# A change to a kernel

A Trainium2 kernel in raw Bass for eight cores. Each change is traced through the code before it is run; then its result is given, and at the end why.

## The inputs

From the reference program:

~~~python
kernel_name = 'mk_sandwich_d1_jaxref_1024_47e4a7'
def setup_inputs(seed: int = 0):
    np.random.seed(seed)
    _w = jnp.asarray
    def _L0_attn_setup():
        import jax, jax.numpy as jnp
        import numpy as np
        DIM = 1024
        HEADS = 16
        DIM_HEAD = 64
        B, S = (4, 2048)
        key = jax.random.key(seed)
        ks = jax.random.split(key, 6)
        sd = 1.0 / np.sqrt(DIM)
        return {'latents': jax.random.normal(ks[0], (B, S, DIM), dtype=jnp.float32), 'ln_gamma': jnp.ones((DIM,), dtype=jnp.float32), 'ln_beta': jnp.zeros((DIM,), dtype=jnp.float32), 'Wq': jax.random.normal(ks[1], (DIM, HEADS * DIM_HEAD), dtype=jnp.float32) * sd, 'Wk': jax.random.normal(ks[2], (DIM, HEADS * DIM_HEAD), dtype=jnp.float32) * sd, 'Wv': jax.random.normal(ks[3], (DIM, HEADS * DIM_HEAD), dtype=jnp.float32) * sd, 'Wo': jax.random.normal(ks[4], (HEADS * DIM_HEAD, DIM), dtype=jnp.float32) * sd}
    _L0_attn_in = _L0_attn_setup()
    def _L0_ffn_setup():
        import jax, jax.numpy as jnp
        import numpy as np
        DIM = 1024
        def _reference_tuple_inner(x, W_r, W_k, W_v, mu_r, mu_k):
            B, T, C = x.shape
            x_prev = jnp.concatenate([jnp.zeros((B, 1, C), x.dtype), x[:, :-1, :]], axis=1)
            xr = mu_r * x + (1.0 - mu_r) * x_prev
            xk = mu_k * x + (1.0 - mu_k) * x_prev
            r = jax.nn.sigmoid(jnp.einsum('btc,dc->btd', xr, W_r))
            k = jnp.einsum('btc,dc->btd', xk, W_k)
            k_act = jnp.square(jax.nn.relu(k))
            out = r * jnp.einsum('btc,dc->btd', k_act, W_v)
            new_state = x[:, -1, :]
            return (out, new_state)
        key = jax.random.key(seed)
        ks = jax.random.split(key, 6)
        B, T, C = (8, 2048, DIM)
        x = jax.random.normal(ks[0], (B, T, C), dtype=jnp.float32)
        s = 1.0 / np.sqrt(C)
        W_r = jax.random.uniform(ks[1], (C, C), jnp.float32, -s, s)
        W_k = jax.random.uniform(ks[2], (C, C), jnp.float32, -s, s)
        W_v = jax.random.uniform(ks[3], (C, C), jnp.float32, -s, s)
        mu_r = jax.random.uniform(ks[4], (C,), jnp.float32)
        mu_k = jax.random.uniform(ks[5], (C,), jnp.float32)
        return {'x': x, 'W_r': W_r, 'W_k': W_k, 'W_v': W_v, 'mu_r': mu_r, 'mu_k': mu_k}
    _L0_ffn_in = _L0_ffn_setup()
    _d = {
        "L0_attn_latents": _L0_attn_in["latents"],
        "L0_attn_ln_gamma": _L0_attn_in["ln_gamma"],
        "L0_attn_ln_beta": _L0_attn_in["ln_beta"],
        "L0_attn_Wq": _L0_attn_in["Wq"],
        "L0_attn_Wk": _L0_attn_in["Wk"],
        "L0_attn_Wv": _L0_attn_in["Wv"],
        "L0_attn_Wo": _L0_attn_in["Wo"],
        "L0_ffn_W_r": _L0_ffn_in["W_r"],
        "L0_ffn_W_k": _L0_ffn_in["W_k"],
        "L0_ffn_W_v": _L0_ffn_in["W_v"],
        "L0_ffn_mu_r": _L0_ffn_in["mu_r"],
        "L0_ffn_mu_k": _L0_ffn_in["mu_k"],
    }
    _x0 = _d["L0_attn_latents"]
    _d["L0_attn_latents"] = jax.random.normal(jax.random.fold_in(jax.random.key(seed), 1), (8, 4096, 1024), dtype=_x0.dtype)
    del _x0
    return _d
~~~

## The kernel

This version passes the check below. Parts that the changes do not touch are left out, as marked.

~~~python
import numpy as np
import concourse.bass as bass
import concourse.mybir as mybir
from concourse.bass_utils import run_bass_kernel_spmd
F32 = mybir.dt.float32
BF16 = mybir.dt.bfloat16
U8 = mybir.dt.uint8
AF = mybir.ActivationFunctionType
ALU = mybir.AluOpType
AX = mybir.AxisListType
EPS = 1e-5
S, D = 4096, 1024
CT = D // 128
NT = S // 128
NCH = S // 512
NP = 8
P1 = 2
PA = 4
P2 = NP - P1
NITEM = NP * 16
NB = NITEM * 8
NU = NITEM * 16
SC = 3
EB = 6
XR = 8
VLAG = 2
FB = 6
ATT_END = 8 * P1 * 16
NC = 9
TILE0 = [4 * c for c in range(8)] + [30]
NTILE = [4] * 7 + [2, 2]
MAIN_END = NB + 8
def tok(c):
    return 128 * NTILE[c]
def tile(c, t):
    return TILE0[c] + t
def chunk_end(c):
    return 52 if c == 0 else P1 * 16 + P2 * (TILE0[c] + NTILE[c]) // 2
def item_of(i):
    if i < P1 * 16:
        return i // 16, i % 16
    j = i - P1 * 16
    if j < 16:
        return P1 + j % 8 // 2, 2 * (j // 8) + j % 2
    if j < 24:
        return P1 + PA + j % 4 // 2, 2 * ((j - 16) // 4) + j % 2
    if j >= 14 * P2:
        return P1 + (j - 14 * P2) % P2, 14 + (j - 14 * P2) // P2
    return P1 + (j % (2 * P2)) // 2, 2 * (j // (2 * P2)) + j % 2
TAIL_BANKS = 6
LAG_O = 13
def make_groups():
    seq = []
    m = 2 * NCH
    pend = None
    def project(p, ch, is_q):
        nonlocal m, pend
        seq.append(("kq", p, ch, is_q, m))
        if pend is not None:
            seq.append(("nrm", pend))
        pend = m // 4 if m % 4 == 3 else None
        m += 1
    def finish(f):
        nonlocal pend
        seq.append(("nrm", pend))
        seq.append(("fin", f))
        pend = None
    for ch in range(NCH):
        for is_q in (0, 1):
            project(1, ch, is_q)
    finish(1)
    for f, p0, p1, v in ((2, P1, P1 + PA, "va"), (3, P1 + PA, NP, "vb")):
        for ch in range(NCH):
            for p in range(p0, p1):
                project(p, ch, 0)
            seq += [(v, ch, it) for it in range(4)]
        for ch in range(2):
            for p in range(p0, p1):
                project(p, ch, 1)
        finish(f)
    for f in range(4, 7):
        for ch in (2 * f - 6, 2 * f - 5):
            for p in range(P1, NP):
                project(p, ch, 1)
        finish(f)
    def tiles(kind, c):
        return [(kind, c, t, ec) for t in range(NTILE[c]) for ec in range(2)]
    def turns(c):
        return [("x", c, n) for n in range(4)]
    def keys(c):
        return [("k", c, f) for f in range(8)]
    seq += tiles("o", 0) + tiles("o", 1) + tiles("r", 0) + [("gap", 0, n) for n in range(6)]
    for c in range(1, 8):
        if c > 1:
            seq += tiles("o", c)
        v = tiles("v", c - 1)
        seq += keys(c - 1) + (v if c < 7 else v[:4] + turns(7) + v[4:])
        if c < 7:
            seq += tiles("r", c)
    seq += tiles("o", 8) + tiles("r", 7) + keys(7) + turns(8) + tiles("v", 7)
    seq += keys(8) + tiles("r", 8) + tiles("v", 8)
    g = 0
    b = FB
    flip = 0
    late = False
    groups, slots = [], {}
    for grp in seq:
        kind = grp[0]
        if kind == "o" and grp[2:] == (0, 0):
            b = max(b, 8 * chunk_end(grp[1]) + LAG_O)
        if kind == "vb":
            parts = (8,)
        elif kind == "r":
            parts = (4, 4)
        elif kind in ("k", "v"):
            parts = (3, 3, 2)
        elif kind in ("nrm", "fin", "x"):
            parts = (1,)
        elif kind == "gap":
            parts = (0,)
        else:
            parts = ((4, 4), (3, 3, 2))[flip]
            flip = 1 - flip
        if late or b + (6 if kind in ("o", "v", "r") else len(parts)) > NB + VLAG:
            late = True
        first = None if late else b
        if not late:
            done = 0
            for n in parts:
                if n:
                    slots.setdefault(b, []).append((g, done, done + n))
                done += n
                b += 1
        groups.append((None if kind == "gap" else g, first, None if late else b - 1) + grp)
        if kind != "gap":
            g += 1
    return groups, slots
GROUPS, SLOTS = make_groups()
REAL = [x for x in GROUPS if x[0] is not None]
KIND_OF = [x[3:] for x in REAL]
G_OF = {x[3:]: x[0] for x in REAL}
TAIL = min(x[0] for x in REAL if x[1] is None)
ENDS = {}
for _x in GROUPS:
    if _x[1] is not None:
        ENDS.setdefault(_x[2], []).append(_x)
LATE = [x for x in GROUPS if x[1] is None]
def bank_of(g):
    return 7 if g < TAIL else (g - TAIL) % TAIL_BANKS
EV_OF = []
_n = {"d": 0, "a": 0}
for _x in REAL:
    _acts = _x[3] in ("o", "k", "x")
    _who = "a" if _x[3] == "r" or (_x[1] is None and _acts) else "d"
    _n[_who] += 1
    EV_OF.append((_who, _n[_who]))
T_OF, T_KIND, T_COUNT = {}, [], []
for _x in REAL:
    if _x[3] in ("o", "v") and _x[6] == 0:
        T_OF[_x[3:6]] = len(T_KIND)
        T_KIND.append(_x[3:6])
        T_COUNT.append(sum(k[0] == _x[3] for k in T_KIND[(len(T_KIND) - 1) % 4::4]))
TH_AT = {}
for _x in REAL:
    if _x[3] == "r" and _x[1] is not None:
        TH_AT.setdefault(2 * _x[2] + 2, []).append(_x)
W_SEQ = []
_busy = [None, None]
_order = [("wo", 0), ("wr", 0)]
for _c in range(1, 7):
    _order += ([("wo", _c)] if _c > 1 else []) + [("wk", _c - 1), ("wv", _c - 1), ("wr", _c)]
for _n, (_name, _wc) in enumerate(_order + [("wk", 6)]):
    W_SEQ.append((_name, _wc, _n % 2, _busy[_n % 2]))
    _end = ("o", 1, 3, 1) if _n == 0 else (_name[1], _wc, NTILE[_wc] - 1, 1)
    _busy[_n % 2] = G_OF[("k", _wc, 7) if _name == "wk" else _end]
W_OF, _wn = {}, [0, 0]
for _name, _wc, _buf, _b in W_SEQ:
    _wn[_buf] += 1
    W_OF[(_name, _wc)] = (_buf, _wn[_buf])
W_TAIL = ("wo", "wv", "wr", "wk")
W_OF[("wo", 1)] = W_OF[("wo", 0)]
for _buf, _name in enumerate(W_TAIL):
    for _wc in (6, 7, 8):
        W_OF.setdefault((_name, _wc), (2 + _buf, 1))
NORM0 = [0, 4, 8, 18, 23, 26, 29, 32]
def norm_range(f):
    return NORM0[f], NORM0[f + 1]
def bias_range(f):
    return ((0, 1), (1, 1), (2, PA), (2 + PA, P2 - PA), (8, P2), (14, P2), (20, P2))[f]
def bias_of(i):
    pair, q = item_of(i)
    return pair if pair < P1 else P1 + P2 * (q // 4) + pair - P1
def fin_of(i):
    pair, q = item_of(i)
    if pair < P1:
        return pair
    return 3 + q // 4 if q >= 4 else 2 if pair < P1 + PA else 3
ITEM_OF_FIN = {}
for _i in range(NITEM):
    ITEM_OF_FIN.setdefault(fin_of(_i), _i)
FIN_AT = {i: f for f, i in ITEM_OF_FIN.items()}
FIN_ALL = ("fin", 6)
Q_N = {(0, ch): ch for ch in range(NCH)}
Q_M = [2 * ch + 1 for ch in range(NCH)]
for _x in REAL:
    if _x[3] == "kq" and _x[6]:
        Q_N[_x[4:6]] = len(Q_M)
        Q_M.append(_x[7])
XS_CH, XS_END, XS_USE = [], [], {}
for _x in REAL:
    if _x[3] in ("kq", "va", "vb") and not (_x[3] == "kq" and _x[4] < P1):
        if not XS_CH or XS_CH[-1] != _x[5 if _x[3] == "kq" else 4]:
            XS_CH.append(_x[5 if _x[3] == "kq" else 4])
            XS_END.append(None)
        XS_END[-1] = _x[0]
        XS_USE[_x[0]] = len(XS_CH) - 1
XS_FIRST = {min(g for g in XS_USE if XS_USE[g] == n): n for n in range(len(XS_CH))}
WQ_AT = [28, 29, 32, 33, 64, 65]
WF_AT = [m for m in range(34, 68) if m not in WQ_AT]
KV_END = G_OF[("vb", NCH - 1, 3)]
COST = {"sq": 0.45, "ksq": 0.45, "os": 1.1, "vs": 1.1, "B": 1.35, "C": 0.8, "C2": 1.4, "D": 0.9,
        "X": 1.75, "Y": 1.75, "Z": 0.3, "E": 1.1}
def pieces(grp):
    kind = grp[3]
    if kind == "kq":
        return [("sq", grp[7], grp[0])]
    if kind == "k":
        return [("ksq", grp[4], grp[5])]
    if kind in ("o", "v"):
        c, t, ec = grp[4:]
        out = [("os" if kind == "o" else "vs", c, t, ec)]
        if ec == 1:
            out += [(stage, c, t) for stage in (("B", "C", "C2", "D") if kind == "o" else ("E",))]
            if kind == "o" and t == NTILE[c] - 1 and c < 7:
                out += [("X", c, k) for k in range(0, CT, 2)]
        return out
    if kind == "r" and grp[4] < 7 and grp[5:] == (NTILE[grp[4]] - 1, 1):
        return [("Y", grp[4], k) for k in range(0, CT, 2)] + [("Z", grp[4], 0)]
    if kind == "x" and grp[5] == 3:
        first, then = ("X", "Y") if grp[4] == 7 else ("Y", "X")
        out = [(stage, grp[4], k) for stage in (first, then) for k in range(0, CT, 2)]
        return out + [("Z", 7, 0)] if grp[4] == 7 else out
    return []
DELAY = {"B": (("os", 1), 2), "C": (("B", None), 0), "C2": (("C", None), 0), "D": (("C2", None), 2),
         "E": (("vs", 1), 2)}
FIRST = {"os": "B", "C": "D", "vs": "E"}
TR_LAG = 5
ON_ACT = ("D", "E")
RANK = {"D": 0, "ksq": 0, "Y": 1, "X": 1, "Z": 1, "os": 2, "B": 2, "C": 2, "C2": 2, "vs": 3, "E": 3}
def plan_pieces():
    plan, mixes, queue, late = [], [], [], {}
    waiting = [x for x in GROUPS if x[1] is None]
    put = {}
    main_end = {x[3:]: x[2] for x in GROUPS}
    def at_batch(what):
        return put.get(what, 4 * NB)
    def may_go(what, b):
        kind, c, k = what[0:3]
        if kind == "X" and c < 7:
            return (c == 0 or at_batch(("Z", c - 1, 0)) <= b and main_end[("k", c - 1, 7)] <= b) and \
                at_batch(("D", c, NTILE[c] - 1)) + TR_LAG + tok(c) * 7 * (k + 2) // 2048 <= b
        if kind == "Z":
            return at_batch(("X", c, CT - 2)) <= b and at_batch(("Y", c, CT - 2)) <= b
        if kind in DELAY:
            (before, ec), delay = DELAY[kind]
            if at_batch((before, c, k) if ec is None else (before, c, k, ec)) + delay > b:
                return False
        i = tile(c, k) - 2
        return kind not in FIRST or i < 0 or any(
            (FIRST[kind], c2, i - TILE0[c2]) in put for c2 in range(NC) if 0 <= i - TILE0[c2] < NTILE[c2])
    def group_may_go(grp, b):
        kind, c, *rest = grp[3:]
        if kind == "o":
            needs = [] if b >= MAIN_END + 3 else [("none", 0, 0)]
        elif kind == "x":
            needs = [("D", c, NTILE[c] - 1)] + ([("Z", 7, 0)] if c == 8 else [("Z", 6, 0)])
        elif kind in ("r", "k"):
            needs = [("X" if kind == "r" else "Y", c, CT - 2)]
        else:
            needs = [("ksq", c, CT - 1)]
        if kind in ("o", "v") and T_OF[(kind, c, rest[0])] >= 4:
            was, c2, t2 = T_KIND[T_OF[(kind, c, rest[0])] - 4]
            needs.append(("D" if was == "o" else "E", c2, t2))
        return all(at_batch(what) < b - 1 for what in needs)
    b = 0
    while b < MAIN_END + 1 or waiting or mixes or queue:
        step = (b - 9) % 8 if 9 <= b < 9 + 8 * NITEM else 7
        room = 1.95 - (0.75, 1.1, 1.05, 1.05, 0.55, 0, 0, 0)[step]
        tail = b > MAIN_END
        here = GROUPS_AT.get(b, [])
        if tail and waiting and group_may_go(waiting[0], b):
            here = [waiting.pop(0)]
            late[here[0][3:]] = b
        now = []
        for grp in here:
            if grp[0] is not None and EV_OF[grp[0]][0] == "d":
                room -= 0.75
            for what in pieces(grp):
                if what[0] in ("sq", "ksq"):
                    now.append(what)
                    put[what] = b
                    room -= 0 if tail and what[0] in ON_ACT else COST[what[0]]
                elif what[0] in ("X", "Y", "Z"):
                    mixes.append(what)
                else:
                    queue.append(what)
        if tail:
            queue = sorted(queue + mixes, key=lambda what: RANK[what[0]])
            mixes = []
        for todo in (mixes, queue):
            skipped = set()
            for what in list(todo):
                cost = COST[what[0]]
                if tail:
                    cost = 0.3 if what[0] in ON_ACT else 1.2 if what[0] in "XY" else cost
                if what[0] in skipped or room < 0.6 * cost:
                    skipped.add(what[0])
                elif may_go(what, b):
                    room -= cost
                    put[what] = b
                    todo.remove(what)
                    now.append(what)
                else:
                    skipped.add(what[0])
        plan.append(now)
        b += 1
        assert b < 2 * NB
    return plan, late
GROUPS_AT = {}
for _x in GROUPS:
    if _x[2] is not None:
        GROUPS_AT.setdefault(_x[2], []).append(_x)
PLAN, LATE_AT = plan_pieces()
PLAN_AT = {what: b for b, now in enumerate(PLAN) for what in now}
ENDS_AT = {x[3:]: LATE_AT.get(x[3:], x[2]) for x in GROUPS}
GROUP_LATE = {LATE_AT[x[3:]]: x for x in LATE}
def on_act(what):
    return what[0] in ON_ACT and PLAN_AT[what] > MAIN_END
ACT_FROM = {kind: min(tile(*what[1:]) for what in PLAN_AT if what[0] == kind and on_act(what))
            for kind in ON_ACT}
def build_nc():
    nc = bass.Bass("TRN2", target_bir_lowering=False)
    x_h = nc.dram_tensor("x", [S, D], F32, kind="ExternalInput").ap()
    w1_h = nc.dram_tensor("w1", [128, CT * 512], F32, kind="ExternalInput").ap()
    w2a_h = nc.dram_tensor("w2a", [128, CT * 256], F32, kind="ExternalInput").ap()
    w2b_h = nc.dram_tensor("w2b", [128, CT * 2304], F32, kind="ExternalInput").ap()
    wf_h = {n: nc.dram_tensor(n, [128, CT * D], F32, kind="ExternalInput").ap()
            for n in ("wo", "wr", "wk", "wv")}
    gam_h = nc.dram_tensor("gamma", [128, CT], F32, kind="ExternalInput").ap()
    bet_h = nc.dram_tensor("beta", [128, CT], F32, kind="ExternalInput").ap()
    mur_h = nc.dram_tensor("mur", [128, CT], F32, kind="ExternalInput").ap()
    muk_h = nc.dram_tensor("muk", [128, CT], F32, kind="ExternalInput").ap()
    out_h = nc.dram_tensor("out", [S, D], F32, kind="ExternalOutput").ap()
    xt_hbm = nc.dram_tensor("xt_h", [NCH * 128, CT * 512], BF16, kind="Internal").ap()
    qt_hbm = nc.dram_tensor("qt_h", [NP * 128, S], BF16, kind="Internal").ap()
    attn_hbm = nc.dram_tensor("attn_h", [D, S], BF16, kind="Internal").ap()
    xn_hbm = nc.dram_tensor("xn_h", [S, D], BF16, kind="Internal").ap()
    wf_hbm = {n: nc.dram_tensor(n + "_b", [128, CT * D], BF16, kind="Internal").ap()
              for n in ("wo", "wr", "wk", "wv")}
    def sem(name):
        return nc.alloc_semaphore(name)
    def sems(name, n):
        return [sem(f"{name}{i}") for i in range(n)]
    d_x = sems("d_x", XR)
    d_w1 = sem("d_w1")
    d_w2a = sem("d_w2a")
    d_w2b = sem("d_w2b")
    d_wq = sems("d_wq", 3)
    d_wc = sem("d_wc")
    d_wb = sem("d_wb")
    d_xt = sem("d_xt")
    d_xs = sems("d_xs", 2)
# ... lines 373 to 428 left out
    fence = nc.alloc_sbuf_tensor("fence", [128, 212800], U8)
    base = 16512
    def at(name, cols, dtype, offset):
        return nc.alloc_sbuf_tensor_at(name, [128, cols], dtype, offset=base + offset)
# ... lines 433 to 438 left out
    w1_sb = at("w1_sb", CT * 512, BF16, 159744)
    wq_sb = [at(f"wq{i}_sb", 2 * D, BF16, o) for i, o in enumerate((155648, 176128, 147456))]
    exp_sb = at("exp_sb", EB * 1024, BF16, 180480)
    xall_sb = at("xall_sb", NCH * CT * 512, BF16, 32768)
# ... lines 443 to 449 left out
    wf_sb = [at(f"wf{i}_sb", CT * D, BF16, o) for i, o in
             enumerate((131072, 147456, 32768, 49152, 65536, 81920))]
    at3b_sb = at("at3b_sb", CT * 512, BF16, 98304)
    xkb_sb = at("xkb_sb", CT * 512, BF16, 106496)
    xnT_sb = at("xnT_sb", CT * 528, BF16, 163840)
    T_sb = [at(f"T{i}_sb", D, F32, o) for i, o in enumerate((172288, 24576, 28672, 176384))]
    o6 = 192768
    os_sb = at("os_sb", 512, F32, o6)
# ... lines 458 to 488 left out
    ps = nc.alloc_psum_tensor("ps", [128, 4096], F32)
# ... lines 490 to 494 left out
    def n_dma(i, k):
        return 16 * (i // k + 1)
    def bank(g, n=512):
        return ps[:, 512 * bank_of(g):512 * bank_of(g) + n]
    def x_chunk(ch, c, n0=0, n=512):
        o = (ch * CT + c) * 512 + n0
        return xall_sb[:, o:o + n]
    def k_at(p, c0, n):
        if p < P1:
            return k1_sb[:, p * S + c0:p * S + c0 + n]
        return k2_sb[:, (p - P1) * S + c0:(p - P1) * S + c0 + n]
    def v_at(p, kt, j):
        if p < P1:
            o = kt * P1 * 128 + p * 128 + 32 * j
            return v1_sb[:, o:o + 32]
        o = kt * P2 * 128 + (p - P1) * 128 + 32 * j
        return v2_sb[:, o:o + 32]
    def mix_k(c):
        return mix_sb if c < 7 else xkb_sb
    def at3(c):
        return at3_sb if c < 8 else at3b_sb
    def wait_emptied(e, g):
        who, n = EV_OF[g]
        e.wait_ge(s_fea if who == "a" else s_fev, n)
    def wait_normed(e, i):
        if i < ACT_FROM["D"]:
            e.wait_ge(s_xn, i + 1)
        else:
            e.wait_ge(s_xna, i + 1 - ACT_FROM["D"])
    def wait_last_norm(e, i):
        if i < ACT_FROM["E"]:
            e.wait_ge(s_n5, i + 1)
        else:
            e.wait_ge(s_n5a, i + 1 - ACT_FROM["E"])
    def wait_t_free(e, n):
        if n >= 4:
            kind, c, t = T_KIND[n - 4]
            if kind == "o":
                wait_normed(e, tile(c, t))
                e.wait_ge(d_x1w[n % 4], 16 * T_COUNT[n - 4])
            else:
                e.wait_ge(d_out[n % 4], 16 * T_COUNT[n - 4])
    def t_half(n, ec):
        return T_sb[n % 4][:, 512 * ec:512 * ec + 512]
    def qst_at(n):
        return qst_sb[:, (n % 3) * 512:(n % 3 + 1) * 512]
    def wait_qst_free(e, n):
        if n >= 3:
            e.wait_ge(d_qs[n % 3], n_dma(n - 3, 3))
            e.wait_ge(s_sq, Q_M[n - 3] + 1)
    def run_sync(e):
# ... lines 546 to 550 left out
        def q_load(i):
            p, q = item_of(i)
            n = Q_N[(p, q // 2)]
            e.wait_ge(d_qs[n % 3], n_dma(n, 3))
            if i >= 6:
                e.wait_ge(s_sct, 16 * (i - 5))
            e.dma_start(out=q_sb[:, (i % 6) * 256:(i % 6 + 1) * 256],
                        in_=qt_hbm[p * 128:(p + 1) * 128, q * 256:q * 256 + 256]
                        ).then_inc(d_q[i % 6], 16)
        def attn_store(i):
            p, q = item_of(i)
            e.wait_ge(s_att, i + 1)
            e.dma_start(out=attn_hbm[p * 128:(p + 1) * 128, q * 256:(q + 1) * 256],
                        in_=attb_sb[:, (i % 2) * 256:(i % 2 + 1) * 256]).then_inc(d_at[i % 2], 16)
        def xs_load(n):
            if n < 2:
                e.wait_ge(s_pv, NT)
            else:
                e.wait_ge(s_fmm, XS_END[n - 2] + 1)
            e.wait_ge(d_xt, 16 * NCH)
            ch = XS_CH[n]
            e.dma_start(out=xs_sb[n % 2][:], in_=xt_hbm[ch * 128:(ch + 1) * 128, :]
                        ).then_inc(d_xs[n % 2], 16)
# ... lines 574 to 587 left out
        def weight_load(b, n, k):
            name, wc, buf, before = W_SEQ[n]
            if k:
                e.wait_ge(s_sct, min(2 * b, NU))
            elif before is None:
                e.wait_ge(s_fmm, (KV_END if n == 0 else G_OF[FIN_ALL]) + 1)
                e.wait_ge(d_wb, 16 * 32)
            else:
                e.wait_ge(s_fmm, before + 1)
            e.dma_start(out=wf_sb[buf][:, k * D:(k + 1) * D],
                        in_=wf_hbm[name][:, k * D:(k + 1) * D]).then_inc(d_wl[buf], 16)
        def tail_weights(k):
            e.wait_ge(s_sct, NU)
            e.wait_ge(s_vs, NB)
            for n in range(CT):
                e.dma_start(out=wf_sb[2 + k][:, n * D:(n + 1) * D],
                            in_=wf_hbm[W_TAIL[k]][:, n * D:(n + 1) * D]).then_inc(d_wl[2 + k], 16)
        def transposes(c):
            for s in range(2):
                e.wait_ge(d_xn[s], 16 * (TILE0[c] + NTILE[c]) // 2)
            if c == 0:
                wait_emptied(e, G_OF[FIN_ALL])
            else:
                e.wait_ge(s_mix, c)
            for k in range(CT):
                t0 = 128 * TILE0[c]
                e.dma_start_transpose(out=xnT_sb[:, k * 528 + 16:k * 528 + 16 + tok(c)],
                                      in_=xn_hbm[t0:t0 + tok(c), k * 128:(k + 1) * 128]
                                      ).then_inc(d_tr[k], 16)
# ... lines 617 to 625 left out
        w_at = {}
        for n, (_, _, _, before) in enumerate(W_SEQ):
            b = ENDS_AT[KIND_OF[KV_END] if n == 0 else FIN_ALL] + 2 if before is None else \
                ENDS_AT[KIND_OF[before]] + 1
# ... lines 630 to 659 left out
        def rstd(i):
            e.wait_ge(s_stat, i + 1)
            sc = rs_sb[:, i % 4:i % 4 + 1]
            if i >= 4:
                e.wait_ge(s_xa, i - 3)
            e.activation(sc, mv_sb[:, 2 * (i % 4) + 1:2 * (i % 4) + 2], AF.Ln, scale=1.0 + EPS,
                         bias=ceps2_c)
            e.drain()
            e.activation(sc, sc, AF.Exp, scale=-0.5).then_inc(s_rstd, 1)
        def turned(ch, c):
            n = ch * CT + c
            if n == 0:
                e.wait_ge(d_wc, 64)
            e.wait_ge(s_tr, n + 1)
            e.activation(x_chunk(ch, c), ps[:, (n % 3) * 512:(n % 3 + 1) * 512], AF.Identity,
                         scale=gcol[:, c:c + 1], bias=bcol[:, c:c + 1]).then_inc(s_tev, 1)
        def key_or_query(ch, r):
            m = 2 * ch + r
            e.wait_ge(s_pq, m + 1)
            src = ps[:, (4 + r) * 512:(5 + r) * 512]
            if r == 0:
                dst = k_at(0, ch * 512, 512)
            else:
                wait_qst_free(e, ch)
                dst = qst_at(ch)
            e.activation(dst, src, AF.Copy).then_inc(s_pqe, 1)
        def value(ch, t):
            kt = 4 * ch + t
            e.wait_ge(s_pv, kt + 1)
            e.activation(v1_sb[:, kt * P1 * 128:(kt + 1) * P1 * 128],
                         ps[:, (6 + kt % 2) * 512:(6 + kt % 2) * 512 + P1 * 128],
                         AF.Copy).then_inc(s_pve, 1)
# ... lines 692 to 704 left out
        def gate(g, c, t, ec):
            if c >= 1 and t < NTILE[c - 1]:
                wait_emptied(e, G_OF[("v", c - 1, t, ec)])
            e.wait_ge(s_fmm, g + 1)
            e.activation(rt_sb[:, t * D + ec * 512:t * D + ec * 512 + 512], bank(g), AF.Tanh,
                         scale=0.5).then_inc(s_fea, 1)
# ... lines 711 to 784 left out
    def run_vector(e):
# ... lines 786 to 795 left out
        def norm_column(n, count):
            e.wait_ge(s_pn, count)
            return e.reduce_max(qm_sb[:, n:n + 1], ps[:, 3 * 512:4 * 512], axis=AX.X)
# ... lines 799 to 818 left out
        def fin_parts(p):
            n0, n1 = norm_range(p)
            e.drain()
            for j in range(4):
                op = e.tensor_scalar_mul(rf_sb[:, j:4 * (n1 - n0):4], qm_sb[:, n0:n1], msk_c[:, j:j + 1])
            op.then_inc(s_rf, 1)
        def most(dst, src, lo, n, r):
            return e.reduce_max(dst, src[:, lo:lo + n * r].rearrange("p (c r) -> p r c", r=r), axis=AX.X)
        def fin_max(f, src):
            if f < 2:
                return most(km_sb[:, 12:14], src, 0, NCH, 2)
            if f == 2:
                most(km_sb[:, 0:PA], src, 0, NCH, PA)
                return most(km_sb[:, P2:P2 + PA], src, NCH * PA, 2, PA)
            if f == 3:
                most(km_sb[:, PA:P2], src, 0, NCH, P2 - PA)
                return most(km_sb[:, P2 + PA:2 * P2], src, NCH * (P2 - PA), 2, P2 - PA)
            return most(km_sb[:, P2:2 * P2], src, 0, 2, P2)
        def fin_bias(f):
            k, n = bias_range(f)
            a = 12 if f < 2 else PA if f == 3 else 0
            b = 13 if f < 2 else a + P2
            e.drain()
            e.scalar_tensor_tensor(prod_sb[:, 0:n], km_sb[:, a:a + n], 1.0 / 64.0,
                                   km_sb[:, b:b + n], ALU.mult, ALU.mult).then_inc(s_prod, 1)
            e.wait_ge(s_root, f + 1)
            e.tensor_scalar_mul(bias_cols[:, k:k + n], root_sb[:, 0:n], -1.0).then_inc(s_bias, 1)
# ... lines 846 to 852 left out
        for a, b1 in (mur_c, muk_c):
            e.tensor_scalar(b1[:], a[:], -1.0, 1.0, ALU.mult, ALU.add)
        def emptied(grp):
            g, _, _, kind, *rest = grp
            if g is None or EV_OF[g][0] == "a":
                return
# ... lines 859 to 908 left out
        def half_stats(n, ec, i, k, eps, signal):
            e.drain()
            d = ln[i % 2]
            e.bn_stats(d["st"][k][:, 6 * ec:6 * ec + 6], t_half(n, ec))
            if ec == 1:
                e.drain()
                e.bn_aggr(d["mv"][k], d["st"][k])
                e.drain()
                e.tensor_scalar_add(d["ve"][k], d["mv"][k][:, 1:2], eps).then_inc(signal, 1)
        def normed(dst, src, i, k):
            d = ln[i % 2]
            return e.tensor_scalar(dst, src, d["mv"][k][:, 0:1], d["rs"][k], ALU.subtract, ALU.mult)
# ... lines 921 to 1052 left out
        for b in range(MAIN_END):
            step = (b - 9) % 8
            if 9 <= b < 9 + 8 * NITEM and step == 0:
                attention((b - 9) // 8, 0)
            for grp in ENDS.get(b, ()):
                emptied(grp)
            if 9 < b < 9 + 8 * NITEM and 1 <= step <= 4:
                attention((b - 9) // 8, step)
# ... lines 1061 to 1070 left out
        def turn(ch, c):
            n = ch * CT + c
            if n >= 3:
                e.wait_ge(s_tev, n - 2)
            for t in range(4):
                if c == 0:
                    e.wait_ge(s_xa, 4 * ch + t + 1)
                xo = ((4 * ch + t) % EB) * D + c * 128
                mm = e.matmul(ps[:, (n % 3) * 512 + t * 128:(n % 3) * 512 + t * 128 + 128],
                              xa_sb[:, xo:xo + 128], ident_sb[:], start=True, stop=True)
            mm.then_inc(s_tr, 1)
        def key_or_query(ch, r):
            e.wait_ge(s_tev, CT * (ch + 1))
            e.wait_ge(d_w1, 32)
            if ch >= 1:
                e.wait_ge(s_pqe, 2 * ch + r - 1)
            for c in range(CT):
                mm = e.matmul(ps[:, (4 + r) * 512:(5 + r) * 512],
                              w1_sb[:, r * D + c * 128:r * D + c * 128 + 128], x_chunk(ch, c),
                              start=(c == 0), stop=(c == CT - 1))
            mm.then_inc(s_pq, 1)
        def value(ch, t):
            kt = 4 * ch + t
            if kt >= 2:
                e.wait_ge(s_pve, kt - 1)
            for c in range(CT):
                o = 2 * D + c * P1 * 128
                mm = e.matmul(ps[:, (6 + kt % 2) * 512:(6 + kt % 2) * 512 + P1 * 128],
                              x_chunk(ch, c, t * 128, 128), w1_sb[:, o:o + P1 * 128],
                              start=(c == 0), stop=(c == CT - 1))
            mm.then_inc(s_pv, 1)
        def norms(dst):
            for j in range(4):
                mm = e.matmul(dst[32 * j:32 * j + 32, :], onesw[:], sq_sb[:, j * 512:(j + 1) * 512],
                              start=True, stop=True, tile_position=(0, 32 * j))
            return mm
        def fin(dst, p):
            n0, n1 = norm_range(p)
            return e.matmul(dst[:, 0:4 * (n1 - n0)], ones_f[:], rf_sb[:, 0:4 * (n1 - n0)],
                            start=True, stop=True)
        def pre_norms(n):
            e.wait_ge(s_sq, 4 * n + 4)
            if n:
                e.wait_ge(s_pnr, n)
            norms(ps[:, 3 * 512:4 * 512]).then_inc(s_pn, 1)
# ... lines 1116 to 1275 left out
    def run_gpsimd(e):
# ... lines 1277 to 1287 left out
        def square(m, src):
            if m >= 4:
                e.wait_ge(s_pn, m // 4)
            e.tensor_tensor(sq_sb[:, (m % 4) * 512:(m % 4 + 1) * 512], src, src, ALU.mult).then_inc(s_sq, 1)
        def q_store(n, p, ch):
            e.dma_start(out=qt_hbm[p * 128:(p + 1) * 128, ch * 512:(ch + 1) * 512],
                        in_=qst_at(n)).then_inc(d_qs[n % 3], 16)
        def root(p):
            np_ = bias_range(p)[1]
            e.wait_ge(s_prod, p + 1)
            e.tensor_tensor(root_sb[:, 0:np_], prod_sb[:, 0:np_], half_c[:, 0:np_],
                            ALU.pow).then_inc(s_root, 1)
# ... lines 1300 to 1311 left out
        def x_load(i):
            e.dma_start(out=x3_sb[:], in_=x_h[i * 128:(i + 1) * 128, :]).then_inc(d_xres, 16)
        def behind(stage, c, k, *rest):
# ... lines 1315 to 1338 left out
            elif stage == "E":
# ... lines 1340 to 1342 left out
                e.dma_start(out=out_h[i * 128:(i + 1) * 128, :], in_=T_sb[n % 4][:], accum_op=ALU.add
                            ).then_inc(d_out[n % 4], 16)
        def first_pass(grp):
            g, _, _, kind, *rest = grp
            if kind == "fin":
                root(rest[0])
# ... lines 1349 to 1369 left out
            elif m in WF_AT:
                n, k = divmod(WF_AT.index(m), 8)
                n = ("wo", "wr", "wk", "wv")[n]
                e.dma_start(out=wf_hbm[n][:, k * D:(k + 1) * D],
                            in_=wf_h[n][:, k * D:(k + 1) * D]).then_inc(d_wb, 16)
        for b in range(len(PLAN)):
            for grp in ENDS.get(b, ()):
                first_pass(grp)
            for what in PLAN[b]:
                behind(*what)
# ... lines 1380 to 1386 left out
def _prep_inputs(L0_attn_latents, L0_attn_ln_gamma, L0_attn_ln_beta, L0_attn_Wq,
# ... lines 1388 to 1392 left out
    pair = lambda a: a.reshape(D, NP, 2, 2, 32).transpose(0, 1, 3, 2, 4).reshape(D, D)
    wq, wk, wv = np.asarray(L0_attn_Wq), np.asarray(L0_attn_Wk), pair(np.asarray(L0_attn_Wv))
    wo = pair(np.asarray(L0_attn_Wo).T).T
    w2 = [cols(w, 1, 2) for w in (wk, wq)]
    w3 = [[cols(w, p, p + 1) for p in range(P1, NP)] for w in (wk, wq)]
    com = {
        "w1": f(np.concatenate([cols(wk, 0, 1), cols(wq, 0, 1), cols(wv, 0, P1)], axis=1)),
        "w2a": f(np.concatenate(w2, axis=1)),
        "w2b": f(np.concatenate(w3[0] + [cols(wv, P1, P1 + PA), cols(wv, P1 + PA, NP)] + w3[1], axis=1)),
        "wo": f(rows(wo).reshape(128, -1)),
        "wr": f(rows(np.asarray(L0_ffn_W_r).T).reshape(128, -1)),
        "wk": f(rows(np.asarray(L0_ffn_W_k).T).reshape(128, -1)),
        "wv": f(rows(np.asarray(L0_ffn_W_v).T).reshape(128, -1)),
        "gamma": f(np.asarray(L0_attn_ln_gamma).reshape(CT, 128).T),
# ... lines 1407 to 1411 left out
def kernel(**inputs):
    x, com = _prep_inputs(**inputs)
    B = x.shape[0]
    nc = build_nc()
    in_maps = [dict(com, x=np.ascontiguousarray(x[b])) for b in range(B)]
    res = run_bass_kernel_spmd(nc, in_maps, core_ids=list(range(B)))
    return np.stack([np.asarray(r["out"], dtype=np.float32) for r in res.results], axis=0)
~~~

## The check

Each version is built for the chip and then run in the instruction-level simulator with its race detector on. The run must end, and the outputs must be finite and agree with the reference within bounds. A version can fail by a data race, a semaphore race, a deadlock, NaN or inf, wrong values, a read of memory that it has not written, or a refusal by the build. The simulator fills memory that was never written with NaN and refuses most reads of bytes that still belong to an earlier tile.

## Change 1, to the kernel above

~~~diff
--- before.py
+++ after.py
@@ -112,7 +112,7 @@
             parts = (8,)
         elif kind == "r":
             parts = (4, 4)
-        elif kind in ("k", "v"):
+        elif kind in ("k", "v") and grp[1] < 5:
             parts = (3, 3, 2)
         elif kind in ("nrm", "fin", "x"):
             parts = (1,)
~~~

### Trace

1. The diff has one hunk, in `make_groups`. For groups of kind "k" or "v" whose chunk `grp[1]` is 5, 6, 7 or 8, `parts` is no longer `(3, 3, 2)`; control falls to the later arms. "k"/"v" match none of "nrm", "fin", "x", "gap", so they reach `else: parts = ((4, 4), (3, 3, 2))[flip]`, and `flip` toggles. Touched: the start batches `b`, `SLOTS`, `GROUPS`, and through them PLAN, LATE, TAIL, bank numbers and event numbers. No buffer, shape or address is named.

2. Does the new condition index legally? For "k" the tuple is `("k", c, f)` and for "v" `("v", c, t, ec)`, so `grp[1]` is the chunk, an integer. Other kinds short-circuit. The build does not stop on a type here.

3. Does each group still cover its eight contraction pieces? `(4, 4)` sums to 8 and `(3, 3, 2)` sums to 8; `slots.setdefault(b, []).append((g, done, done + n))` records 0..4, 4..8 or 0..3, 3..6, 6..8. Other kinds already alternate between both forms, "o" and "kq" among them, and "r" uses `(4, 4)`. The part size is thus generic, and k's and v's contraction length is CT = 8 either way.

4. How many batches move? Chunk 5 has keys 8 groups and values 4*2 = 8 groups: 16 groups at 3 batches = 48 before. Alternating, 8 at 2 and 8 at 3 = 40. Chunk 5 is consumed in the c = 6 turn: `keys(5) + v(5)` and then `tiles("r", 6)`. Chunk 6 comes in the c = 7 turn, after `tiles("o", 7)`. Each "o" chunk start is held by `b = max(b, 8 * chunk_end(grp[1]) + LAG_O)`. `chunk_end(6)` = 32 + 6*28/2 = 116, giving 928 + 13 = 941; `chunk_end(7)` = 32 + 6*30/2 = 122 after NTILE[7] = 2 (28 + 2 = 30), giving 976 + 13 = 989. NB = 1024, and the late threshold is 1026.

5. Where does the c = 6 turn fall? From 941: o(6) has 8 groups alternating, 20 batches, to about 961; keys(5) 8 groups at 3 = 24, to 985; v(5) 24, to 1009; r(6) 16, to 1025, with `b + 6 > 1026` turning late at b > 1020. After the change keys(5) takes 20, to 981, v(5) 20, to 1001, r(6) 16, to 1017, and o(7) starts at max(1017, 989) = 1017. So previously the last r(6) groups (from b = 1021, about two of them) were late; now r(6) fits whole, and o(7) at 1017, then 1019 or 1020, may enter the main part with one or two groups.

6. This shift moves TAIL from within r(6) to within o(7). Which constants assume the split? `("o", 7)` weights: W_SEQ's order runs c in 1..6 with ("wk", 6) last, so wo for chunk 7 comes from `W_OF.setdefault((_name, _wc), (2 + _buf, 1))`, a tail buffer. `tail_weights` waits `e.wait_ge(s_sct, NU)` and `e.wait_ge(s_vs, NB)`: all scores and all NB value batches finished. wo for chunk 6 is in the streamed buffers.

7. Question: does an "o" group of chunk 7 before MAIN_END need the tail buffer? The buffers 2..5 at 32768..98303 lie over `xall_sb` offset region, reused by attention storage, so the tail load must follow NB batches of `s_vs`. A main o(7) group at b = 1017 is issued by the tensor engine in batch slot 1017, while values of later batches come after it on the same in-order queue. It would wait on `d_wl[2]` = 128, which needs `s_vs` = 1024, which needs batches behind it. That is a cycle.

8. Is the placement at 1017 firm? Check flip parity and slack. Main groups before 941: c = 5 turn begins at `chunk_end(5)` = 32 + 72 = 104, 832 + 13 = 845; o(5) 20, keys(4) 24, v(4) 24, r(5) 16 total 84, ending 929 < 941. So o(6) starts at 941 regardless. o(6): eight alternating groups, 20. Changed k and v: 16 alternating, 40. r(6): 8 groups at 2 = 16. The sum is 76, so 1017 in either parity. Late check for o: 1017 + 6 = 1023 > 1026 is false, so o(7, 0, 0) is placed in the main part. The next is at 1019 or 1020: 1025 or 1026, also not greater.

9. Does o(7) also need attention output? `8 * chunk_end(7) + 13` = 989 covers that. The loader `at3_load` and the tensor engine's `operands` are left out, so the exact wait for weights is unseen, yet W_OF gives only (2, 1) for ("wo", 7). Without a wait the read would come ahead of the tail load instead.

10. Before the change o(7) was late: r(6) ended past 1020 with `late` set. The shift makes two o(7) groups wait, mid-stream, for weights loaded only after all 1024 value batches. With `s_vs` counting batches after slot 1017, the wait cannot be met. The forecast is a deadlock, with a build-time failure in the planner as the smaller possibility.

Verdict before the run: it deadlocks (chance of passing: 6 in 100).

### Result

The version deadlocked.

~~~text
DeadlockException: Deadlock detected!
simulate(): machine quiescent with 5 timeline(s) still parked — deadlock:
  Core 0: SP waits for DVE, DVE waits for PE, PE waits for SP.
  Core 0: SP is stuck at I-1420 (EventSemaphore, just before kernel.py:563): s_att (Sem179) is 126 and must be >= 127. DVE I-12512 (TensorTensor, kernel.py:1051) would add 1, but comes 18 instructions after I-12494, where DVE is stuck; 1 more instruction would add to it.
  Core 0: DVE is stuck at I-12494 (EventSemaphore, just before kernel.py:908): s_fmm (Sem180) is 418 and must be >= 419. PE I-63657 (Matmult, kernel.py:1217) would add 1, but comes 70 instructions after I-63587, where PE is stuck; 63 more instructions would add to it.
  Core 0: PE is stuck at I-63587 (EventSemaphore, just before kernel.py:1217): d_wl2 (Sem133) is 0 and must be >= 128. SP I-1424 (DMACopy, kernel.py:603) would add 16, but comes 4 instructions after I-1420, where SP is stuck; 7 more instructions would add to it.
  Core 0: ACT is stuck at I-7122 (EventSemaphore, just before kernel.py:720): s_sct (Sem175) is 2036 and must be >= 2037. PE I-63609 (Matmult, kernel.py:1239) would add 1, but comes 22 instructions after I-63587, where PE is stuck; 11 more instructions would add to it.
  Core 0: PL is stuck at I-66446 (EventSemaphore, just before kernel.py:1321): s_a3 (Sem183) is 28 and must be >= 29. DVE I-12535 (TensorScalarPtr, kernel.py:917) would add 1, but comes 41 instructions after I-12494, where DVE is stuck; 3 more instructions would add to it.
~~~

## Trying a fix

Steps 6 to 10 found this fault. PE is stuck because `d_wl2` is 0, not 128. SP is held at `s_att` 126 by DVE, whose `s_fmm` is 418 and needs 419. A repair must keep chunk 7's "o" groups, whose weights exist only in tail buffers, in the tail.

~~~diff
--- before.py
+++ after.py
@@ -122,5 +122,6 @@
             parts = ((4, 4), (3, 3, 2))[flip]
             flip = 1 - flip
-        if late or b + (6 if kind in ("o", "v", "r") else len(parts)) > NB + VLAG:
+        if late or (kind == "o" and grp[1] >= 7) or \
+                b + (6 if kind in ("o", "v", "r") else len(parts)) > NB + VLAG:
             late = True
         first = None if late else b
~~~

With `late` set at the first "o" group of chunk 7, no batch before the tail reads a tail buffer, so SP can reach its loads. The alternating k and v parts stay, and all of r(6) still fits, ending at batch 1016. `TAIL` now begins at an "o" group instead of inside r(6), which moves tail banks and evacuation order. Left-out tail code could depend on that, but the lookups are generic, so a pass is likely. Chance of passing: 84 in 100.

The patched version passed the check.

The run confirms that the build and the simulator accept all of `o(7)` in the tail; the patched version was not run on a chip. It cures the fault: no batch before the tail needs a tail buffer. All of change 1 stays; given up is the overlap of two `o(7)` groups with the main part. "A repair must keep" is too strong: a streamed `("wo", 7)` entry in `W_SEQ`, loaded behind groups that come earlier on PE, could also break the cycle. The waits that repair would meet are partly in left-out lines.

## Why change 1 failed

A group may stand in the main part only if its weights can arrive before the batches queued behind it on PE. `W_SEQ` streams weights that way, but has no `("wo", 7)`. In the passing kernel nothing stated this rule: the longer `keys(5)` and `v(5)` made the last two `r(6)` groups late, and `late` then held all of `o(7)`. The same waits would hang a chip (not run); the Trainium skill's page on debugging hangs names unsatisfiable semaphore waits as a cause.

The trace in hindsight. The forecast was right. Steps 6 to 8 decided it. The recount agrees: 941 + 20 + 40 + 16 = 1017, and a third `o(7)` group at 1022 would go late, so two groups enter. Step 7's "reused by attention storage" rested on left-out lines. Step 9 left the weight wait open; the result settles it, since PE is parked on `d_wl2`. The message adds a second link that the trace did not follow: SP is parked at `s_att` before it reaches the `s_sct` and `s_vs` waits. The patched version states in `make_groups` the boundary that the old batch lengths had kept by chance.

To carry over. When a change moves groups in a schedule with a main and a late part, by their length, order or start, recount which groups cross the boundary. Then check that the loads those groups wait for do not themselves wait for work queued behind the groups.
